# A change to a kernel

A Trainium2 kernel in raw Bass. Each change is traced through the code before it is run; then its result is given, and at the end why.

## The inputs

From the reference program:

~~~python
kernel_name = 'mk_flamingo_gated_d1_seqx_r8_b4b61e'
~~~

The reference program's inputs, by name, type and shape:

~~~text
x: float32 [16, 128, 128]
ctx_2048: float32 [16, 128, 256]
mask_BxS2_fk1: float32 [16, 128]
g_xattn: float32 [1]
g_ffn: float32 [1]
L0_xattn_W_src: float32 [256, 256]
L0_xattn_b_src: float32 [256]
L0_xattn_W_tgt: float32 [128, 128]
L0_xattn_b_tgt: float32 [128]
L0_xattn_W_out: float32 [128, 256]
L0_xattn_b_out: float32 [128]
L0_ffn_w1: float32 [8, 352, 128]
L0_ffn_w2: float32 [8, 128, 352]
L0_ffn_w3: float32 [8, 352, 128]
L0_ffn_new_w1: float32 [1, 352, 128]
L0_ffn_new_w2: float32 [1, 128, 352]
L0_ffn_new_w3: float32 [1, 352, 128]
L0_ffn_gate_weight: float32 [8, 128]
L0_ffn_new_gate_weight: float32 [1, 128]
L0_ffn_gate_bias: float32 [1]
~~~

## The kernel

This version passes the check below. Parts that the changes do not touch are left out, as marked.

~~~python
from contextlib import ExitStack
import concourse.bass as bass
from concourse import mybir
ALU = mybir.AluOpType
ACT = mybir.ActivationFunctionType
AX = mybir.AxisListType
F32 = mybir.dt.float32
BF16 = mybir.dt.bfloat16
I32 = mybir.dt.int32
F32R = mybir.dt.float32r
P = 128
NB = 16
D = 128
FC = 2
H, HD = 8, 16
HP = 32
UN = 4
NG = NB // UN
GT = UN * P
NE, HID = 9, 352
CH = [0, 128, 224]
NC = len(CH)
KH_POOL, KH_DVE = 1, 2
HH, RH = H // 2, P // 2
NT = 2 * NB + NE - 1
TR = 8
PARTS = [slice(0, 4), slice(4, 8), slice(8, 12), slice(12, 14), slice(14, 16)]
RW = D + 2
C_ID, C_WEIGHT = D, D + 1
CAP = NB * P + P
EARLY = (TR, TR)
TILES = EARLY + (NT - sum(EARLY),)
PACK, SHIFT = TR // 2, NE
NOWHERE = 1 << 20
SCALE = HD ** -0.5
MASKED = -1.0e30
LN_EPS = 1e-5
TOP_EPS = 1e-20
KNEE = 8.0
FLOOR = -88.72
STRETCH = 1024.0
CONSTS = {"ident": P, "head_rows": HH, "experts": NE, "rows_below": P, "first_rows": NE, "first_ids": 2 * UN, "nowhere": 1}
ROW_CONSTS = {"first_tiles": NE, "experts_upto": NE * NE, "tiles": NT, "digits": NT}
ROUNDER = 1.5 * 2.0 ** 23
NCTX, WARM = 3, 24
def build(nc, x, ctxT, mask, maskT, g2, consts, row_consts, w_srcT, b_src, w_tgtT, b_tgt, w_outT, b_out,
          w13T, w2T, gateT, gate_b, x_rows, y_rows, out):
    with ExitStack() as ctx:
        def sb(name, shape, dt=F32):
            return ctx.enter_context(nc.sbuf_tensor(name, shape, dt))
        def ps(name, shape):
            return ctx.enter_context(nc.psum_tensor(name, shape, F32))
        def sem(name):
            return ctx.enter_context(nc.semaphore(name))
# ... lines 55 to 85 left out
        GZ = UN * NE
# ... lines 87 to 92 left out
        both = sb("both", [P, UN, NE], BF16)
# ... lines 94 to 106 left out
        ids_in = sb("ids_in", [P, TR], I32)
        xg, xg_high, xg_low, ids, zero = sb("xg", [P, TR, RW]), sb("xg_high", [P, 2, P], F32R), sb("xg_low", [P, 2, P], F32R), sb("ids", [P, TR], I32), sb("zero", [P, 1], I32)
        flat = [t[:].rearrange("p a h t -> p (a h t)") for t in (probs, probsT)]
        gated, hid = (flat[0][:, i * 2 * HID:(i + 1) * 2 * HID].rearrange("p (r h) -> p r h", r=2) for i in range(2))
# ... lines 111 to 115 left out
        with ExitStack() as projections:
            mask_b, ctx_r, xn1, xn1T, kT = (projections.enter_context(nc.sbuf_tensor(n, shape, F32)) for n, shape in (
# ... lines 118 to 121 left out
        ps_a, ps_b = ps("ps_a", [P, GT]), ps("ps_b", [P, GT])
        bank = [score_ps[:, i // 2, UN * (i % 2):UN * (i % 2) + UN, :] for i in range(4)]
        bank += [pt_ps[:, 0, :, :], pt_ps[:, 1, :, :]]
        bank = [b.rearrange("p a t -> p (a t)") for b in bank] + [ps_a[:, :], ps_b[:, :]]
        ld_src, ld_first, ld_bias, ld_out, ld_mask, ld_gate, ld_row = (sem(n) for n in (
            "ld_src", "ld_first", "ld_bias", "ld_out", "ld_mask", "ld_gate", "ld_row"))
        ld_res = sem("ld_res")
        ones_set = sem("ones_set")
# ... lines 130 to 137 left out
        ld_y = [sem(f"ld_y{n}") for n in range(len(PARTS))]
        st_out = sem("st_out")
        dve_chain, act_chain, pool_set, table_chain = sem("dve_chain"), sem("act_chain"), sem("pool_set"), sem("table_chain")
        scaled_w = sem("scaled_w")
        stats1, var1, rstd1, ln1 = sem("stats1"), sem("var1"), sem("rstd1"), sem("ln1")
        scale1 = sem("scale1")
        xn1_turned, xn1_copied = sem("xn1_turned"), sem("xn1_copied")
        v_mm, k_mm, q_mm, r_mm = sem("v_mm"), sem("k_mm"), sem("q_mm"), sem("r_mm")
        v_done, k_done, q_done, r_done = sem("v_done"), sem("k_done"), sem("q_done"), sem("r_done")
        kh_pool, kh_dve, kh_act, res_done, bias_set = sem("kh_pool"), sem("kh_dve"), sem("kh_act"), sem("res_done"), sem("bias_set")
        v_set, scores, lessened, prob = (sem(n) for n in ("v_set", "scores", "lessened", "prob"))
        pt_a, pt_b, pt_copied, pv, o_copied = sem("pt_a"), sem("pt_b"), sem("pt_copied"), sem("pv"), sem("o_copied")
        o_turned, rdened, normed, ul_turned, ul_copied = (sem(n) for n in ("o_turned", "rdened", "normed", "ul_turned", "ul_copied"))
        o_mm, x2_done, eps_added, var2, rstd2, ln2 = (sem(n) for n in (
            "o_mm", "x2_done", "eps_added", "var2", "rstd2", "ln2"))
        lg_mm, lg_kept, lg_ready, sig_exp, route_chain = (sem(n) for n in (
            "lg_mm", "lg_kept", "lg_ready", "sig_exp", "route_chain"))
        ids_cast, ids_copied, kept, w_high, w_low = sem("ids_cast"), sem("ids_copied"), sem("kept"), sem("w_high"), sem("w_low")
        pad_set, chosen, ranked, ranks_kept, weighed, label_set, rows_known, table_set = (sem(n) for n in (
            "pad_set", "chosen", "ranked", "ranks_kept", "weighed", "label_set", "rows_known", "table_set"))
        x_turned, x_high, x_low, h1_mm, h3_mm, silu_done, hid_done = (sem(n) for n in (
            "x_turned", "x_high", "x_low", "h1_mm", "h3_mm", "silu_done", "hid_done"))
        hid_turned, hid_copied, y_mm, y_done, y_added = (sem(n) for n in ("hid_turned", "hid_copied", "y_mm", "y_done", "y_added"))
        block = ctx.enter_context(nc.Block())
        def turns(step):
            for k in range(NB + 1):
                step(k, k % UN, k // UN)
        def routed(k, r, at):
            group, rest = divmod(k - at, UN)
            return group if r == at % UN and 0 <= group < NG else None
        def on(k, lag):
            return 0 <= k - lag < NB
        def after(b, n):
            return b >= n
        def tile_turns(eng, step, between):
            for k in range(sum(EARLY)):
                step(k, k % TR, k // TR)
                between(k)
            with eng.Fori(sum(EARLY) // TR, NT // TR) as i:
                for r in range(TR):
                    step(i * TR + r, r, i)
            for k in range(NT, NT + 3):
                step(k, k % TR, k // TR)
        def has(k, lag):
            return not isinstance(k, int) or 0 <= k - lag < NT
        @block.sync
        def _(sp):
            def load_x(n):
                sp.dma_start(xs[:, n * UN:(n + 1) * UN, :], x[n * UN:(n + 1) * UN].rearrange("b t d -> t b d")).then_inc(ld_x[n], 16)
            def load_ctx(j):
                cols = slice(j * GT, (j + 1) * GT)
                sp.dma_start(ctx_r[:, j % NCTX, :, :], ctxT[:, :, cols]).then_inc(ld_ctx[j], 16)
            def load_mask(j):
                cols = slice(j * GT, (j + 1) * GT)
                sp.dma_start(mask_b[:, cols], mask[cols].partition_broadcast(P)).then_inc(ld_msk[j], 16)
            def load_w13(n):
                sp.dma_start(w13_low[:, 3 * n:3 * n + 3].bitcast(F32), w13T[3 * n:3 * n + 3].rearrange("e p a b -> p e a b")).then_inc(ld_w13[n], 16)
            load_x(0)
            load_ctx(0)
            sp.dma_start(w_src[:], w_srcT).then_inc(ld_src, 16)
            sp.dma_start(cst[:], consts).then_inc(ld_first, 16)
            sp.dma_start(w_tgt[:], w_tgtT).then_inc(ld_first, 16)
            load_mask(0)
            load_ctx(1)
            load_mask(1)
            load_x(2)
            load_ctx(2)
            load_mask(2)
            sp.dma_start(gate_w[:], gateT).then_inc(ld_gate, 16)
            sp.dma_start(gate_bb[:], gate_b.partition_broadcast(P)).then_inc(ld_gate, 16)
            load_w13(0)
            load_x(3)
            sp.wait_ge(r_mm, 2 + NG - NCTX)
            load_ctx(3)
            load_mask(3)
            load_w13(1)
# ... lines 214 to 250 left out
        def _(act):
# ... lines 252 to 259 left out
            def norm(j):
                act.wait_ge(rstd1, j + 1)
                if j >= 2:
                    act.wait_ge(xn1_turned, j - 1)
                for b in range(UN):
                    at = j * UN + b
                    last = nc.scalar.activation(xn1[:, j % 2, b, :], xs[:, at, :], ACT.Identity, scale=rs1[:, at:at + 1], bias=off1[:, at:at + 1])
                last.then_inc(ln1, 1)
            def high(e):
                act.wait_ge(ld_w13[e // 3], 16)
                nc.scalar.copy(w13_high[:, e], w13_low[:, e].bitcast(F32)).then_inc(w_high, 1)
            norm(0)
            def scale_out():
                act.wait_ge(ld_out, 2 * 16)
                nc.scalar.activation(tgates[:], gates[:], ACT.Tanh).then_inc(act_chain, 1)
                act.wait_ge(act_chain, 1)
                nc.scalar.activation(w_outg[:], w_out[:], ACT.Copy, scale=tgates[:, 0:1]).then_inc(scaled_w, 1)
            def scale_bias():
                act.wait_ge(ld_res, 16)
                nc.scalar.activation(b_resg[:], b_res[:], ACT.Copy, scale=tgates[:, 0:1]).then_inc(scaled_w, 1)
# ... lines 280 to 297 left out
            def exps(k, r, half):
                act.wait_ge(lessened, 2 * k + half + 1)
                if after(k, 2):
                    act.wait_ge(pt_b, k - 1)
                for h in range(half * UN, (half + 1) * UN):
                    last = nc.scalar.activation(probs[:, r % 2, h, :], score_ps[:, r % 2, h, :], ACT.Exp,
                                                bias=less[:, r % 2, h:h + 1])
                last.then_inc(prob, 1)
            def step(k, r, i):
                if on(k, 1):
                    b, q = k - 1, (r - 1) % 2
                    if after(b, 2):
                        act.wait_ge(pv, b - 1)
                    act.wait_ge(pt_a, b + 1)
                    nc.scalar.copy(probsT[:, q, 0:UN, :], pt_ps[:, 0, :, :]).then_inc(pt_copied, 1)
                    act.wait_ge(pt_b, b + 1)
                    nc.scalar.copy(probsT[:, q, UN:H, :], pt_ps[:, 1, :, :]).then_inc(pt_copied, 1)
                if on(k, 2) or on(k, 3):
                    turned_back(k)
                if on(k, 0):
                    exps(k, r, 0)
                if on(k, 1):
                    b = k - 1
                    act.wait_ge(pv, b + 1)
                    if after(b, 2):
                        act.wait_ge(o_turned, b - 1)
                    nc.scalar.copy(oT[:, (r - 1) % 2, :, :], ps_a[:, 0:2 * P].rearrange("p (a t) -> p a t", a=2)).then_inc(o_copied, 1)
                if on(k, 0):
                    exps(k, r, 1)
                if k < 2:
                    high(7 + k)
                if routed(k, r, 6) is not None:
                    sigmoid_exps(routed(k, r, 6))
            def sigmoid_exps(g):
                act.wait_ge(lg_ready, g + 1)
                if g >= 1:
                    act.wait_ge(weighed, g)
                nc.scalar.activation(sigs[:], logits[:], ACT.Exp, scale=-1.0).then_inc(sig_exp, 1)
            def turned_back(k):
                act.wait_ge(ul_turned, k - 1)
                if k >= 4:
                    act.wait_ge(o_mm, min(k - 3, NB))
                low, high = 0 if on(k, 2) else 1, 2 if on(k, 3) else 1
                nc.scalar.copy(ulT[:, k % 2, low:high, :], ps_b[:, low * P:high * P].rearrange("p (a t) -> p a t", a=high - low)).then_inc(ul_copied, 1)
            turns(step)
            nc.scalar.preload_act_table(ACT.Silu)
            def tile(k, r, i):
                if has(k, 0):
                    act.wait_ge(x_turned, k + 1)
                    if not isinstance(k, int) or k >= 2:
                        act.wait_ge(h3_mm, k - 1)
                    nc.scalar.copy(xg_high[:, r % 2, :], bank[6][:, 0:P]).then_inc(x_high, 1)
                if has(k, 1):
                    t, q = k - 1, (r - 1) % 2
                    act.wait_ge(h1_mm, t + 1)
                    if not isinstance(t, int) or t >= 2:
                        act.wait_ge(hid_done, t - 1)
                    nc.scalar.activation(gated[:, q, :], bank[q][:, 0:HID], ACT.Silu).then_inc(silu_done, 1)
                if has(k, 3):
                    t, place = k - 3, (r - 3) % TR
                    turn = i if r >= 3 else i - 1
                    act.wait_ge(y_mm, t + 1)
                    if not isinstance(k, int) or t >= TR:
                        act.wait_ge(st_y[place], turn * 16)
                    nc.scalar.activation(yt[:, place, :], bank[5][:, 0:D], ACT.Copy, scale=xg[:, place, C_WEIGHT:C_WEIGHT + 1]).then_inc(y_done, 1)
                if has(k, 2):
                    t, q = k - 2, r % 2
                    act.wait_ge(hid_turned, t + 1)
                    if not isinstance(t, int) or t >= 2:
                        act.wait_ge(y_mm, t - 1)
                    nc.scalar.copy(hidT[:, q, :, :], bank[4][:, 0:NC * P].rearrange("p (c t) -> p c t", c=NC)).then_inc(hid_copied, 1)
            def between(k):
                if k == 0:
                    turned_back(NB + 1)
                if k == 2:
                    turned_back(NB + 2)
                if k == 3:
                    sigmoid_exps(NG - 1)
                    nc.scalar.preload_act_table(ACT.Silu)
            tile_turns(act, tile, between)
        @block.gpsimd
        def _(pool):
# ... lines 380 to 389 left out
            def rstd(j):
                here = slice(j * UN, (j + 1) * UN)
                pool.wait_ge(var1, j + 1)
                nc.gpsimd.tensor_tensor(rs1[:, here], ve1[:, here], minus_half[:], ALU.pow).then_inc(scale1, 1)
                nc.gpsimd.tensor_tensor(less1[:, here], mv1[:, here, 0], minus_one[:], ALU.mult).then_inc(scale1, 1)
                pool.wait_ge(scale1, 2 * j + 2)
                nc.gpsimd.tensor_tensor(off1[:, here], less1[:, here], rs1[:, here], ALU.mult).then_inc(rstd1, 1)
# ... lines 397 to 412 left out
            def step(k, r, i):
                if on(k, 0):
                    if after(k, UN):
                        pool.wait_ge(pv, k - UN + 1)
                    nc.gpsimd.tensor_tensor(v_cur[:, r, :, 0:HD + 1], vals[:, k, :, :], factors[:, k:k + 1, :].to_broadcast([P, H, HD + 1]), ALU.mult).then_inc(v_set, 1)
                if on(k, 3):
                    rstd2_of(k - 3)
                for p in range(UN):
                    if routed(k, r, 2 * UN + 1 + min(p, 2)) is not None:
                        scatter(routed(k, r, 2 * UN + 1 + min(p, 2)), p)
                if on(k, 3):
                    keep(k - 3)
            def keep(b):
                par, place = b // UN % 2, b % UN
                pool.wait_ge(ln2, b + 1)
                nc.gpsimd.tensor_copy(stage[:, par, 1, place, 0:D], stage[:, par, 0, place, 0:D]).then_inc(kept, 1)
            def rstd2_of(b):
                q = b % 2
                pool.wait_ge(var2, b + 1)
                nc.gpsimd.tensor_scalar(ve2[:, q:q + 1], mv2[:, q, 1:2], LN_EPS, None, ALU.add).then_inc(eps_added, 1)
                pool.wait_ge(eps_added, b + 1)
                nc.gpsimd.tensor_tensor(rs2[:, q:q + 1], ve2[:, q:q + 1], minus_half[:, 0:1], ALU.pow).then_inc(rstd2, 1)
            def scatter(g, p):
                par = g % 2
                pool.wait_ge(label_set, g + 1)
                if g == 0 and p == 0:
                    pool.wait_ge(st_pad, 2 * 16)
                pool.wait_ge(kept, g * UN + p + 1)
                for c in range(2):
                    pool.indirect_dma_start(x_rows[:, :], bass.IndirectOffsetOnAxis(ap=slot[:, par, c, p:p + 1], axis=0), stage[:, par, c, p, :], None,
                                            bounds_check=last_slot, oob_is_err=False).then_inc(st_rows[p] if g < NG - 1 else st_last[p], 16)
            pool.wait_ge(v_done, NG + 1)
# ... lines 445 to 449 left out
            def tile(k, r):
                pool.wait_ge(ids_cast, k + 1)
                nc.gpsimd.tensor_tensor(ids[:, r:r + 1], ids_in[:, r:r + 1], zero[:], ALU.add).then_inc(ids_copied, 1)
                pool.wait_ge(ids_copied, k + 1)
                pool.wait_ge(y_done, k + 1)
                pool.indirect_dma_start(y_rows[:, :], bass.IndirectOffsetOnAxis(ap=ids[:, r:r + 1], axis=0), yt[:, r, :], None,
                                        bounds_check=last_row, oob_is_err=False).then_inc(st_y[r], 16)
            rstd2_of(NB - 2)
# ... lines 458 to 470 left out
        def _(dve):
            links = [0]
            def link(ins):
                links[0] += 1
                ins.then_inc(dve_chain, 1)
                dve.wait_ge(dve_chain, links[0])
# ... lines 477 to 480 left out
            def stats(j):
                dve.wait_ge(ld_x[j], 16)
                for b in range(j * UN, (j + 1) * UN):
                    nc.vector.bn_stats(st1[:, b, :], xs[:, b, :]).then_inc(stats1, 1)
                dve.wait_ge(stats1, (j + 1) * UN)
                for b in range(j * UN, (j + 1) * UN):
                    last = nc.vector.bn_aggr(mv1[:, b, :], st1[:, b, :])
                link(last)
                here = slice(j * UN, (j + 1) * UN)
                nc.vector.tensor_scalar(ve1[:, here], mv1[:, here, 1], LN_EPS, None, ALU.add).then_inc(var1, 1)
            def mask_bias(j):
                cols = slice(j * GT, (j + 1) * GT)
                nc.vector.tensor_scalar(bias_b[:, cols], mask_b[:, cols], 0.0, MASKED, ALU.is_equal, ALU.mult).then_inc(bias_set, 1)
            def from_consts():
                dve.wait_ge(ld_mask, 16)
                dve.wait_ge(ld_first, 2 * 16)
                nc.vector.tensor_copy(factors[:, :, 0:HD], mask_t[:].unsqueeze(2).to_broadcast([P, NB, HD]))
                nc.vector.tensor_scalar(factors[:, :, HD:HD + 1], mask_t[:].unsqueeze(2), 0.0, None, ALU.not_equal).then_inc(bias_set, 1)
                nc.vector.tensor_copy(rows_below[:], part["rows_below"])
                nc.vector.tensor_copy(placed[:, 1, UN, :], part["first_rows"])
                nc.vector.memset(reach[:], 0.0)
                nc.vector.memset(used[:], 0.0)
                nc.vector.memset(experts_packed[:, NT // PACK:], 0)
            stats(0)
            dve.wait_ge(ld_bias, 3 * 16)
            def low(e):
                dve.wait_ge(w_high, e + 1)
                nc.vector.tensor_tensor(w13_low[:, e], w13_low[:, e].bitcast(F32), w13_high[:, e].bitcast(F32), ALU.subtract).then_inc(w_low, 1)
            def spread(j):
                dve.wait_ge(k_done, j + 2)
                for h in range(KH_POOL, KH_DVE):
                    last = nc.vector.tensor_scalar(kheads[:, h, j * GT:(j + 1) * GT], kT[:, j % 2, :], head_rows[:, h:h + 1], None, ALU.mult)
                last.then_inc(kh_dve, 1)
            for j in range(NG):
                r, here, cols = j % 2, slice(j * UN, (j + 1) * UN), slice(j * GT, (j + 1) * GT)
                dve.wait_ge(v_mm, j + 1)
                nc.vector.tensor_tensor(vals[:, here, :, 0:HD], bank[0].rearrange("p (b h d) -> p b h d", b=UN, h=H),
                                        b_val[:].rearrange("p (h d) -> p h d", h=H).unsqueeze(1).to_broadcast([P, UN, H, HD]), ALU.add).then_inc(v_done, 1)
                if j == 0:
# ... lines 520 to 523 left out
                dve.wait_ge(kh_act, j + 1)
                nc.vector.scalar_tensor_tensor(kT[:, r, :], bank[1], b_key[:, 0:1], mask_b[:, cols], ALU.add, ALU.mult).then_inc(k_done, 1)
                dve.wait_ge(q_mm, j + 1)
                nc.vector.scalar_tensor_tensor(qT[:, cols], bank[2], b_qry[:, 0:1], mask_b[:, cols], ALU.add, ALU.mult).then_inc(q_done, 1)
                mask_bias(j)
                if j == 0:
# ... lines 530 to 534 left out
                dve.wait_ge(r_mm, j + 3)
                nc.vector.tensor_tensor(xs[:, here, :], bank[3].rearrange("p (b d) -> p b d", b=UN), xs[:, here, :], ALU.add).then_inc(r_done, 1)
                if j + 1 < NG:
                    spread(j)
# ... lines 539 to 541 left out
            LINKS = {"clamp": 1, "keys": 4, "choose": 3, "weigh": 4, "place": 2}
            def route_link(g, stage_name, ins):
                route_links[stage_name] = route_links.get(stage_name, 0) + 1
                before = sum(n for name, n in LINKS.items() if list(LINKS).index(name) < list(LINKS).index(stage_name))
                ins.then_inc(route_chain, 1)
                dve.wait_ge(route_chain, g * sum(LINKS.values()) + before + route_links[stage_name])
            def clamp(g):
                route_links.clear()
                dve.wait_ge(lg_kept, g + 1)
                nc.vector.tensor_scalar(logits[:, 0:GZ], z[:], FLOOR, None, ALU.max).then_inc(lg_ready, 1)
                route_link(g, "clamp", nc.vector.tensor_scalar(key[:].rearrange("p b e -> p (b e)"), z[:], FLOOR, KNEE, ALU.max, ALU.min))
                assert route_links["clamp"] == LINKS["clamp"]
            def make_keys(g):
                route_links.clear()
                dve.wait_ge(sig_exp, g + 1)
                route_link(g, "keys", nc.vector.tensor_scalar(sigs[:], sigs[:], 1.0, None, ALU.add))
                route_link(g, "keys", nc.vector.reciprocal(sigs[:], sigs[:]))
                knee = sigs[:, GZ:GZ + 1]
                route_link(g, "keys", nc.vector.tensor_scalar(over[:], sigs[:, 0:GZ], knee, knee, ALU.max, ALU.subtract))
                flat_key = key[:].rearrange("p b e -> p (b e)")
                route_link(g, "keys", nc.vector.scalar_tensor_tensor(flat_key, over[:], STRETCH, flat_key, ALU.mult, ALU.add))
                assert route_links["keys"] == LINKS["keys"]
# ... lines 564 to 578 left out
            def of_choices(v):
                return v.unsqueeze(1).to_broadcast([P, 2, GZ])
            flat_choices, flat_of, flat_slots = (t[:].rearrange("p c b e -> p c (b e)") for t in (choices, chosen_of, slots_of))
            def weigh(g):
# ... lines 583 to 591 left out
                nc.vector.scalar_tensor_tensor(stage[:, g % 2, :, :, C_WEIGHT], sel_sig[:], tgates[:, 1:2], total[:].unsqueeze(1).to_broadcast([P, 2, UN]),
                                               ALU.mult, ALU.mult).then_inc(weighed, 1)
                nc.vector.tensor_scalar(stage[:, g % 2, :, :, C_ID], part["first_ids"].rearrange("p (c b) -> p c b", c=2), 2.0 * UN * g, None, ALU.add)
                assert route_links["weigh"] == LINKS["weigh"]
            def place_rows(g):
                route_links.clear()
                dve.wait_ge(ranks_kept, g + 1)
                ranked_row = placed[:, g % 2, 0:UN, :].rearrange("p b e -> p (b e)")
                route_link(g, "place", nc.vector.tensor_tensor(flat_slots, flat_choices, of_choices(ranked_row), ALU.mult))
                route_link(g, "place", nc.vector.tensor_reduce(slot_f[:], slots_of[:], AX.X, ALU.add))
                assert route_links["place"] == LINKS["place"]
            def label_rows(g):
                nc.vector.tensor_copy(slot[:, g % 2], slot_f[:]).then_inc(label_set, 1)
            def maxima(k, r, half):
                here = slice(half * UN, (half + 1) * UN)
                dve.wait_ge(scores, 2 * k + half + 1)
                nc.vector.tensor_reduce(less[:, r % 2, here], score_ps[:, r % 2, here, :], AX.X, ALU.max, negate=True).then_inc(lessened, 1)
            def unturn(b, q):
                dve.wait_ge(o_turned, b + 1)
                turned = ps_b[:, 0:2 * P].rearrange("p (h c) -> p h c", h=H)
                nc.vector.reciprocal(rden[:, q, :], turned[:, :, HD]).then_inc(rdened, 1)
                dve.wait_ge(rdened, b + 1)
                if b >= 2:
                    dve.wait_ge(ul_turned, b - 1)
                nc.vector.tensor_tensor(upd[:, q, :].rearrange("p (h d) -> p h d", h=H), turned[:, :, 0:HD],
                                        rden[:, q, :].unsqueeze(2).to_broadcast([P, H, HD]), ALU.mult).then_inc(normed, 1)
            def norm2(b):
                q, par, place = b % 2, b // UN % 2, b % UN
                dve.wait_ge(rstd2, b + 1)
                if b >= 2 * UN:
                    dve.wait_ge(st_rows[place], (b // UN - 1) * 32)
                nc.vector.scalar_tensor_tensor(stage[:, par, 0, place, 0:D], xs[:, b, :], mv2[:, q, 0:1], rs2[:, q:q + 1].to_broadcast([P, D]),
                                               ALU.subtract, ALU.mult).then_inc(ln2, 1)
            def logits_of(g):
                dve.wait_ge(lg_mm, g * UN + UN)
                nc.vector.tensor_tensor(z[:].rearrange("p (b e) -> p b e", b=UN), ps_b[:, 3 * P:3 * P + GZ].rearrange("p (b e) -> p b e", b=UN),
                                        gate_bb[:].unsqueeze(1).to_broadcast([P, UN, NE]), ALU.add).then_inc(lg_kept, 1)
            def keep_ranks(g):
                dve.wait_ge(ranked, g + 1)
                nc.vector.tensor_tensor(placed[:, g % 2], ps_b[:, 3 * P + GZ:3 * P + 2 * GZ + NE].rearrange("p (b e) -> p b e", e=NE),
                                        placed[:, (g + 1) % 2, UN:UN + 1, :].to_broadcast([P, UN + 1, NE]), ALU.add).then_inc(ranks_kept, 1)
            def second(b):
                q = b % 2
                if b == 0:
                    dve.wait_ge(res_done, NG)
                dve.wait_ge(o_mm, b + 1)
                nc.vector.tensor_tensor(xs[:, b, :], ps_b[:, 2 * P:3 * P], xs[:, b, :], ALU.add).then_inc(x2_done, 1)
                dve.wait_ge(x2_done, b * 2 + 1)
                nc.vector.bn_stats(st2[:, q, :], xs[:, b, :]).then_inc(x2_done, 1)
                dve.wait_ge(x2_done, b * 2 + 2)
                if b >= 2:
                    dve.wait_ge(ln2, b - 1)
                nc.vector.bn_aggr(mv2[:, q, :], st2[:, q, :]).then_inc(var2, 1)
            def step(k, r, i):
                if on(k, 0):
                    maxima(k, r, 0)
                if on(k, 2):
                    unturn(k - 2, r % 2)
                if on(k, 3):
                    norm2(k - 3)
                if on(k, 0):
                    maxima(k, r, 1)
                if 2 + k < NE:
                    low(2 + k)
                if routed(k, r, UN + 3) is not None:
                    make_keys(routed(k, r, UN + 3))
                if routed(k, r, 2 * UN) is not None:
                    weigh(routed(k, r, 2 * UN))
                if k == 3 * UN + 1:
                    table_counts(0)
                if k == 3 * UN + 2:
                    table_rows(0)
                if on(k, 2):
                    dve.wait_ge(o_mm, k - 1)
                    if routed(k, r, UN + 2) is not None:
                        logits_of(routed(k, r, UN + 2))
                    if routed(k, r, 2 * UN) is not None:
                        keep_ranks(routed(k, r, 2 * UN))
                    second(k - 2)
                if routed(k, r, UN + 3) is not None:
                    choose(routed(k, r, UN + 3))
                if routed(k, r, 2 * UN) is not None:
                    place_rows(routed(k, r, 2 * UN))
                    label_rows(routed(k, r, 2 * UN))
                if routed(k, r, UN + 2) is not None:
                    clamp(routed(k, r, UN + 2))
            table_links = [0]
            def table_link(ins):
                table_links[0] += 1
                ins.then_inc(table_chain, 1)
                dve.wait_ge(table_chain, table_links[0])
            def table_span(n):
                return TILES[n], slice(0, TILES[n]), [1, TILES[n], NE]
            def table_counts(n):
                tiles, first, by_expert = table_span(n)
# ... lines 687 to 691 left out
                table_link(nc.vector.scalar_tensor_tensor(tile_count[:], in_tiles[:], ROUNDER, part["first_tiles"][0:1], ALU.add, ALU.subtract))
                table_link(nc.vector.tensor_tensor(tiles_of[:], tile_count[:], used[:, 0:NE], ALU.subtract))
                table_link(nc.vector.tensor_tensor(upto[:], part["experts_upto"][0:1].rearrange("p (e f) -> p e f", e=NE),
                                                   tiles_of[:].unsqueeze(1).to_broadcast([1, NE, NE]), ALU.mult))
                table_link(nc.vector.tensor_reduce(end[:], upto[:], AX.X, ALU.add))
                nc.vector.scalar_tensor_tensor(jump[:], used[:, 1:NE + 1], float(CAP // P), tile_count[:], ALU.add, ALU.subtract)
                table_link(nc.vector.tensor_tensor(passed[:, first], part["tiles"][0:1, first].unsqueeze(2).to_broadcast(by_expert),
                                                   end[:].unsqueeze(1).to_broadcast(by_expert), ALU.is_ge))
            def table_rows(n):
                tiles, first, by_expert = table_span(n)
                at = sum(TILES[:n])
                packs = slice(at // PACK, (at + tiles) // PACK)
                table_link(nc.vector.tensor_tensor(jumped[:, first], passed[:, first], jump[:].unsqueeze(1).to_broadcast(by_expert), ALU.mult))
                nc.vector.tensor_reduce(expert_f[:, first], passed[:, first], AX.X, ALU.add)
                table_link(nc.vector.tensor_reduce(row_f[:, first], jumped[:, first], AX.X, ALU.add))
                nc.vector.scalar_tensor_tensor(digits[:, first], expert_f[:, first], NE - 1.0, part["digits"][0:1, first], ALU.min, ALU.mult)
                table_link(nc.vector.scalar_tensor_tensor(row_f[:, first], row_f[:, first], used[:, 0:1], part["tiles"][0:1, first], ALU.add, ALU.add))
                nc.vector.tensor_scalar(row_of[:, at:at + tiles], row_f[:, first], float(NE * CAP // P), float(P), ALU.min, ALU.mult).then_inc(rows_known, 1)
                table_link(nc.vector.tensor_reduce(packed_f[:, packs], digits[:, first].rearrange("p (n d) -> p n d", d=PACK), AX.X, ALU.add))
                nc.vector.tensor_copy(experts_packed[:, packs], packed_f[:, packs]).then_inc(table_set, 1)
            def table_used(n):
                tiles, first, by_expert = table_span(n)
                table_link(nc.vector.tensor_scalar(reach[:, 1:NE + 1], end[:], float(tiles), None, ALU.min))
                if n:
                    table_link(nc.vector.tensor_tensor(step_of[:], reach[:, 1:NE + 1], reach[:, 0:NE], ALU.subtract))
                    table_link(nc.vector.tensor_tensor(used[:, 0:NE], used[:, 0:NE], step_of[:], ALU.add))
                else:
                    table_link(nc.vector.tensor_tensor(used[:, 0:NE], reach[:, 1:NE + 1], reach[:, 0:NE], ALU.subtract))
            turns(step)
            unturn(NB - 1, 1)
            def tile(k, r, i):
                if has(k, 0):
                    dve.wait_ge(x_high, k + 1)
                    if not isinstance(k, int) or k >= 2:
                        dve.wait_ge(h3_mm, k - 1)
                    nc.vector.tensor_tensor(xg_low[:, r % 2, :], bank[6][:, 0:P], xg_high[:, r % 2, :].bitcast(F32), ALU.subtract).then_inc(x_low, 1)
                if has(k, 1):
                    t, q = k - 1, (r - 1) % 2
                    dve.wait_ge(silu_done, t + 1)
                    dve.wait_ge(h3_mm, t + 1)
                    if not isinstance(t, int) or t >= 2:
                        dve.wait_ge(hid_turned, t - 1)
                    nc.vector.tensor_tensor(hid[:, q, :], gated[:, q, :], bank[2 + q][:, 0:HID], ALU.mult).then_inc(hid_done, 1)
                if has(k, 3):
                    t, place = k - 3, (r - 3) % TR
                    turn = i if r >= 3 else i - 1
                    dve.wait_ge(ld_tile[place], turn * 16 + 16)
                    if not isinstance(k, int) or t >= TR:
                        dve.wait_ge(st_y[place], turn * 16)
                    nc.vector.tensor_copy(ids_in[:, place:place + 1], xg[:, place, C_ID:C_ID + 1]).then_inc(ids_cast, 1)
            def between(k):
                if k == 0:
                    norm2(NB - 2)
                    table_used(0)
                if k == 1:
                    second(NB - 1)
                if k == 2:
                    norm2(NB - 1)
                    table_counts(1)
                    logits_of(NG - 1)
                    clamp(NG - 1)
                if k == 3:
                    table_rows(1)
                if k == 4:
                    make_keys(NG - 1)
# ... lines 757 to 775 left out
        def _(pe):
            pe.wait_ge(ones_set, 1)
            for n in range(WARM):
                nc.tensor.matmul(bank[5], ones[:], ones[:].unsqueeze(1).to_broadcast([P, UN, P]), start=True, stop=True)
            pe.wait_ge(ld_src, 16)
            for j in range(NG):
# ... lines 782 to 784 left out
                for b in range(UN):
                    for f in range(FC):
                        last = nc.tensor.matmul(bank[0][:, b * P:(b + 1) * P], ctx_r[:, here, f, b * P:(b + 1) * P], w_src[:, f, D:2 * D],
                                                start=(f == 0), stop=(f == FC - 1))
                last.then_inc(v_mm, 1)
# ... lines 790 to 797 left out
                for f in range(FC):
                    last = nc.tensor.matmul(bank[1], w_src[:, f, 0:D], ctx_r[:, here, f, :], start=(f == 0), stop=(f == FC - 1))
                last.then_inc(k_mm, 1)
                pe.wait_ge(xn1_copied, j + 2)
                pe.wait_ge(q_done, j + 1)
                nc.tensor.matmul(bank[2], w_tgt[:], xn1T[:, r, :], start=True, stop=True).then_inc(q_mm, 1)
                pe.wait_ge(scaled_w, 1)
                pe.wait_ge(r_done, j + 1)
                for b in range(UN):
                    last = nc.tensor.matmul(bank[3][:, b * P:(b + 1) * P], xn1T[:, r, b * P:(b + 1) * P], w_outg[:, 0, :], start=True, stop=True)
                last.then_inc(r_mm, 1)
            def score_products(k, r, pair, half):
                rows, heads = slice(half * RH, (half + 1) * RH), slice(2 * pair, 2 * pair + 2)
                nc.tensor.matmul(score_ps[:, r % 2, half * HH + 2 * pair:half * HH + 2 * pair + 2, :], qT[rows, k * P:(k + 1) * P],
                                 kheads[rows, heads, k * P:(k + 1) * P], start=(pair == 0), stop=False, tile_position=(half * RH, 0),
                                 skip_group_check=True)
            def score_bias(k, r, half):
                rows = slice(half * RH, (half + 1) * RH)
                nc.tensor.matmul(score_ps[:, r % 2, half * HH:(half + 1) * HH, :], share[rows, :],
                                 bias_b[rows, k * P:(k + 1) * P].unsqueeze(1).to_broadcast([RH, HH, P]),
                                 start=False, stop=True, tile_position=(half * RH, 0), skip_group_check=True).then_inc(scores, 1)
            def step(k, r, i):
                if k == 0:
                    pe.wait_ge(q_done, NG + 1)
                if k == 1:
                    pe.wait_ge(r_done, NG + 1)
                if isinstance(k, int) and k == UN:
                    pe.wait_ge(kh_pool, NG + 2)
                    pe.wait_ge(kh_dve, NG)
                    pe.wait_ge(kh_act, NG + 2)
                    pe.wait_ge(bias_set, 1 + NG)
                if on(k, 0):
                    if after(k, 2):
                        pe.wait_ge(prob, 2 * k - 2)
                    for pair in range(2):
                        for half in range(2):
                            score_products(k, r, pair, half)
                    for half in range(2):
                        score_bias(k, r, half)
                if on(k, 2):
                    turn_out(k - 2)
                if on(k, 1):
                    b, q = k - 1, (r - 1) % 2
                    for half, done in enumerate((pt_a, pt_b)):
                        pe.wait_ge(prob, 2 * b + half + 1)
                        if after(b, 1):
                            pe.wait_ge(pt_copied, b * 2 - 1 + half)
                        for h in range(UN):
                            last = nc.tensor.transpose(pt_ps[:, half, h, :], probs[:, q, half * UN + h, :], ident)
                        last.then_inc(done, 1)
                if on(k, 2) or on(k, 3):
                    turn_rows(k)
                if on(k, 1):
                    b, q, place = k - 1, (r - 1) % 2, (r - 1) % UN
                    pe.wait_ge(v_set, b + 1)
                    if after(b, 1):
                        pe.wait_ge(o_copied, b)
                    for h in range(H):
                        pe.wait_ge(pt_copied, b * 2 + 1 + h // UN) if h % UN == 0 else None
                        row = HP * (h % UN)
                        last = nc.tensor.matmul(ps_a[row:row + HP, (h // UN) * P:(h // UN + 1) * P], v_cur[:, place, h, :], probsT[:, q, h, :],
                                                start=True, stop=True, tile_position=(0, row))
                    last.then_inc(pv, 1)
                if on(k, 2) or on(k, 3):
                    gate_and_out(k)
            def rank(g):
                pe.wait_ge(chosen, g + 1)
                sel, at = both[:].rearrange("p b e -> p (b e)"), 3 * P + GZ
                nc.tensor.matmul(ps_b[:, at:at + GZ], rows_below[:], sel, start=True, stop=False, skip_group_check=True)
                for n in range(1, UN):
                    nc.tensor.matmul(ps_b[:, at + n * NE:at + GZ], ones[:], sel[:, 0:(UN - n) * NE], start=False, stop=(n == UN - 1), skip_group_check=True)
                for b in range(UN):
                    last = nc.tensor.matmul(ps_b[:, at + GZ:at + GZ + NE], ones[:], both[:, b, :], start=(b == 0), stop=(b == UN - 1), skip_group_check=True)
                last.then_inc(ranked, 1)
            def keep_busy(free_bank, times):
                for n in range(times):
                    nc.tensor.matmul(bank[free_bank], ones[:], ones[:].unsqueeze(1).to_broadcast([P, UN, P]), start=True, stop=True)
            def turn_out(b):
                if b == NB - 2:
                    keep_busy(2 * (b % 2), 3)
                pe.wait_ge(o_copied, b + 1)
                if b >= 1:
                    pe.wait_ge(x2_done, (b - 1) * 2 + 1)
                for a in range(2):
                    last = nc.tensor.transpose(ps_b[:, a * P:(a + 1) * P], oT[:, b % 2, a, :], ident)
                last.then_inc(o_turned, 1)
            def turn_rows(k):
                if on(k, 2):
                    if k >= 3 * UN and k % UN == 0:
                        keep_busy(2 * ((k - 1) % 2), 8 if k < NB else 5)
                    pe.wait_ge(normed, k - 1)
                    if routed(k, k % UN, 2 * UN) is not None:
                        rank(routed(k, k % UN, 2 * UN))
                    last = nc.tensor.transpose(ps_b[:, 0:P], upd[:, k % 2, :], ident)
                if on(k, 3):
                    b = k - 3
                    pe.wait_ge(ln2, b + 1)
                    if not on(k, 2):
                        pe.wait_ge(x2_done, NB * 2 - 1)
                    last = nc.tensor.transpose(ps_b[:, P:2 * P], stage[:, b // UN % 2, 0, b % UN, 0:D], ident)
                last.then_inc(ul_turned, 1)
            def gate_and_out(k):
                pe.wait_ge(ul_copied, k - 1)
                if on(k, 3):
                    at = 3 * P + (k - 3) % UN * NE
                    nc.tensor.matmul(ps_b[:, at:at + NE], ulT[:, k % 2, 1, :], gate_w[:], start=True, stop=True).then_inc(lg_mm, 1)
                if on(k, 2):
                    nc.tensor.matmul(ps_b[:, 2 * P:3 * P], ulT[:, k % 2, 0, :], w_outg[:, 1, :], start=True, stop=True).then_inc(o_mm, 1)
            pe.wait_ge(v_done, NG + 1)
            pe.wait_ge(k_done, NG + 1)
            pe.wait_ge(kh_pool, 2 + 2)
            pe.wait_ge(kh_dve, 2)
            pe.wait_ge(kh_act, 2 + 2)
            pe.wait_ge(bias_set, 1 + 2)
            pe.wait_ge(ld_gate, 2 * 16)
            turns(step)
            turn_out(NB - 1)
            pe.wait_ge(table_set, 1)
            pe.wait_ge(w_low, NE)
            pe.wait_ge(ld_w2, 16)
            early, late, unpacked = pe.alloc_register("early"), pe.alloc_register("late"), {}
            def unpack_next(i, n):
                pe.reg_load(late if n % 2 else early, experts_packed[0:1, bass.ds(i * 2 + n, 1)])
            def expert(at):
                if at not in unpacked:
                    pack = pe.snap(early if 0 <= at < PACK else late, min_val=0, max_val=SHIFT ** PACK - 1)
                    unpacked[at] = pe.snap(pack // SHIFT ** (at % PACK) % SHIFT)
                return unpacked[at]
            def hidden(dst, q, e, a):
                def of(w):
                    return w[:, bass.ds(e, 1), a, :].rearrange("p o h -> p (o h)")
                nc.tensor.matmul(dst[:, 0:HID], xg_low[:, q, :], of(w13_high), start=True, stop=False)
                nc.tensor.matmul(dst[:, 0:HID], xg_high[:, q, :], of(w13_low), start=False, stop=False)
                return nc.tensor.matmul(dst[:, 0:HID], xg_high[:, q, :], of(w13_high), start=False, stop=True)
            unpack_next(0, 0)
            def tile(k, r, i):
                if r == 0:
                    unpacked.clear()
                if has(k, 0):
                    if r % PACK == PACK - 1:
                        if isinstance(k, int) and r == TR - 1:
                            pe.wait_ge(table_set, i + 2)
                        unpack_next(i, r // PACK + 1)
                    pe.wait_ge(ld_tile[r], i * 16 + 16)
                    if not isinstance(k, int) or k >= 1:
                        pe.wait_ge(x_low, k)
                    nc.tensor.transpose(bank[6][:, 0:P], xg[:, r, 0:D], ident).then_inc(x_turned, 1)
                if has(k, 1):
                    t, q = k - 1, (r - 1) % 2
                    e = expert(r - 1)
                    pe.wait_ge(x_low, t + 1)
                    if not isinstance(t, int) or t >= 2:
                        pe.wait_ge(hid_done, t - 1)
                    hidden(bank[q], q, e, 0).then_inc(h1_mm, 1)
                    hidden(bank[2 + q], q, e, 1).then_inc(h3_mm, 1)
                if has(k, 3):
                    t3, q3 = k - 3, (r - 3) % 2
                    e3 = expert(r - 3)
                    pe.wait_ge(hid_copied, t3 + 1)
                    if not isinstance(t3, int) or t3 >= 1:
                        pe.wait_ge(y_done, t3)
                    for c in range(NC):
                        last = nc.tensor.matmul(bank[5][:, 0:D], hidT[:, q3, c, :], w2[:, bass.ds(e3, 1), c, :].rearrange("p o d -> p (o d)"),
                                                start=(c == 0), stop=(c == NC - 1))
                    last.then_inc(y_mm, 1)
                if has(k, 2):
                    t2, q2 = k - 2, r % 2
                    pe.wait_ge(hid_done, t2 + 1)
                    if not isinstance(t2, int) or t2 >= 1:
                        pe.wait_ge(hid_copied, t2)
                    for c, c0 in enumerate(CH):
                        last = nc.tensor.transpose(bank[4][:, c * P:(c + 1) * P], hid[:, q2, c0:c0 + P], ident)
                    last.then_inc(hid_turned, 1)
            def between(k):
# ... lines 972 to 982 left out
                if k == 6:
                    rank(NG - 1)
            tile_turns(pe, tile, between)
def kernel(x, ctx_2048, mask_BxS2_fk1, g_xattn, g_ffn, L0_xattn_W_src, L0_xattn_b_src, L0_xattn_W_tgt, L0_xattn_b_tgt,
# ... lines 987 to 991 left out
    def split(a):
        return a.reshape(-1, P, a.shape[1]).transpose(1, 0, 2)
    ew1 = np.concatenate([L0_ffn_w1, L0_ffn_new_w1], axis=0)
    ew2 = np.concatenate([L0_ffn_w2, L0_ffn_new_w2], axis=0)
# ... lines 996 to 999 left out
    parts = {
        "ident": np.eye(P),
        "head_rows": (np.arange(P)[:, None] // HD % HH == np.arange(HH)) * SCALE,
        "experts": np.arange(NE),
        "first_tiles": ROUNDER + np.arange(NE) * (CAP // P),
        "experts_upto": (np.arange(NE)[None, :] <= np.arange(NE)[:, None]).reshape(-1),
        "tiles": np.arange(NT),
        "first_rows": np.arange(NE) * CAP,
        "first_ids": (np.arange(UN) * 2 + np.arange(2)[:, None]).reshape(1, -1) + np.arange(P)[:, None] * 2 * NB,
        "nowhere": NOWHERE + np.arange(P)[:, None],
        "digits": np.tile(float(SHIFT) ** np.arange(PACK), NT // PACK),
        "rows_below": np.arange(P)[:, None] < np.arange(P)[None, :],
    }
    consts = np.concatenate([np.broadcast_to(parts[n], (P, w)) for n, w in CONSTS.items()], axis=1).astype(np.float32)
# ... lines 1014 to 1035 left out
    args = [nc.dram_tensor(k, v.shape, mybir.dt.from_np(v.dtype), kind="ExternalInput").ap() for k, v in arrays.items()]
    out = nc.dram_tensor("out_0", (NB, P, D), F32, kind="ExternalOutput").ap()
    x_rows = nc.dram_tensor("x_rows", (NE * CAP + P, RW), F32).ap()
    y_rows = nc.dram_tensor("y_rows", (2 * NB * P, D), F32).ap()
    build(nc, *args, x_rows, y_rows, out)
    r = run_bass_kernel_spmd(nc, [arrays], core_ids=[0])
    return r.results[0]["out_0"]
~~~

## The check

Each version is built for the chip and then run in the instruction-level simulator with its race detector on. The run must end, and the outputs must be finite and agree with the reference within bounds. A version can fail by a data race, a semaphore race, a deadlock, NaN or inf, wrong values, a read of memory that it has not written, or a refusal by the build. The simulator fills memory that was never written with NaN and refuses most reads of bytes that still belong to an earlier tile. The race detector takes semaphore waits and drains, with what follows from them, as order. Queue order serves between TensorE's matmuls and transposes, except in the row-tile case below; on another engine it does not order a compute instruction's write after an earlier compute instruction's read, whatever the distance. It also counts as data races, when nothing orders them, two engines on one PSUM bank and 32-partition quadrant, reads included; two matmuls from different row tiles of one tiling mode into one bank and quadrant; and two Pool instructions in which different Q7 cores both read or both write the same 16 partitions, the cores being counted from each operand's start partition. A wait on an engine's compute instruction covers its earlier compute instructions. Most reads of SBUF or PSUM bytes last written under another tensor's name are refused, padding included.

## Change 1, to the kernel above

~~~diff
--- before.py
+++ after.py
@@ -178,6 +178,8 @@
                     step(i * TR + r, r, i)
             for k in range(NT, NT + 3):
                 step(k, k % TR, k // TR)
+        def rounds_on_dve(k):
+            return isinstance(k, int) and k == 4
         def has(k, lag):
             return not isinstance(k, int) or 0 <= k - lag < NT
         @block.sync
@@ -342,7 +344,7 @@
             turns(step)
             nc.scalar.preload_act_table(ACT.Silu)
             def tile(k, r, i):
-                if has(k, 0):
+                if has(k, 0) and not rounds_on_dve(k):
                     act.wait_ge(x_turned, k + 1)
                     if not isinstance(k, int) or k >= 2:
                         act.wait_ge(h3_mm, k - 1)
@@ -721,6 +723,10 @@
             unturn(NB - 1, 1)
             def tile(k, r, i):
                 if has(k, 0):
+                    if rounds_on_dve(k):
+                        dve.wait_ge(x_turned, k + 1)
+                        dve.wait_ge(h3_mm, k - 1)
+                        nc.vector.tensor_copy(xg_high[:, r % 2, :], bank[6][:, 0:P]).then_inc(x_high, 1)
                     dve.wait_ge(x_high, k + 1)
                     if not isinstance(k, int) or k >= 2:
                         dve.wait_ge(h3_mm, k - 1)
@@ -858,6 +864,8 @@
                         last = nc.tensor.matmul(ps_a[row:row + HP, (h // UN) * P:(h // UN + 1) * P], v_cur[:, place, h, :], probsT[:, q, h, :],
                                                 start=True, stop=True, tile_position=(0, row))
                     last.then_inc(pv, 1)
+                if on(k, 2) and routed(k, r, 2 * UN) is not None:
+                    rank(routed(k, r, 2 * UN))
                 if on(k, 2) or on(k, 3):
                     gate_and_out(k)
             def rank(g):
@@ -886,8 +894,6 @@
                     if k >= 3 * UN and k % UN == 0:
                         keep_busy(2 * ((k - 1) % 2), 8 if k < NB else 5)
                     pe.wait_ge(normed, k - 1)
-                    if routed(k, k % UN, 2 * UN) is not None:
-                        rank(routed(k, k % UN, 2 * UN))
                     last = nc.tensor.transpose(ps_b[:, 0:P], upd[:, k % 2, :], ident)
                 if on(k, 3):
                     b = k - 3
~~~

### Trace

1. The hunks, in order:
- `rounds_on_dve(k)`: new helper, true only for Python integer `k == 4`.
- ACT `tile`: the copy `bank[6]` → `xg_high`, its waits on `x_turned` and `h3_mm`, and its `x_high` increment are skipped at tile 4.
- DVE `tile`: at tile 4 it does that copy, with `x_turned`, `h3_mm` and `x_high`.
- PE `step`: `rank(g)` is called after the pv matmuls, before `gate_and_out(k)`; it writes `ps_b` columns from 3P+GZ, waits on `chosen`, increments `ranked`.
- PE `turn_rows`: `rank` is removed from between the `normed` wait and the first transpose.

2. Which tiles are altered? `tile_turns` calls integer k for 0..15 and 40..42, and a loop expression between them. Only k=4, r=4 matches on both engines, so exactly one copy is made for tile 4.

3. Can two producers of `x_high` mix? ACT adds 1..4 for tiles 0..3, and DVE has already passed `dve.wait_ge(x_high, 4)` in tile 3. DVE then makes it 5. ACT's next increment is tile 5, behind `x_turned >= 6`. PE's transpose of tile 5 sits behind `pe.wait_ge(x_low, 5)`, and that increment is by DVE after `x_high >= 5`. Hence 5 can come only from DVE, and 6 is ordered after it.

4. `xg_high` slot 0 at tile 4: the last reader is PE's `hidden` of tile 2, covered by `dve.wait_ge(h3_mm, 3)`. The subtraction reads the slot after `x_high >= 5`, so the same-engine read has its semaphore. PE's reads of tile 4 wait on `x_low >= 5`. ACT's next write of slot 0, tile 6, waits on `h3_mm >= 5`, past tile 4. `bank[6]` is written by the transpose before `x_turned` 5 and overwritten only after `x_low` 5.

5. Legality of the copy: VectorE reads one PSUM input in fp32 and writes SBUF; DVE already writes an F32R tile in `xg_low`. The operand is allowed. DVE's wait for h3_mm 3 is met in PE step 3, before the transpose of tile 4, so no cycle arises.

6. `rank` trips: `routed(k, r, 8)` is non-None at k=8, 12, 16, for g=0, 1, 2; `on(k, 2)` holds at all three. g=3 stays in the `between` call. GZ=36, so it writes columns 420..464 of `ps_b`, a single 2 KiB bank, on all quadrants.

7. Who uses this bank around the new place? At k=8 PE now runs `turn_rows(8)`: it waits `normed >= 7`, transposes into `ps_b[:, 0:P]` and `ps_b[:, P:2 * P]`, and increments `ul_turned` to 7. ACT's `turned_back(8)` waits `act.wait_ge(ul_turned, 7)` and reads `ps_b[:, low * P:high * P]`, columns 0..255. Question: is that read finished before `rank(0)` writes?

8. PE waits between `ul_turned` and `rank(0)`: `v_set >= 8` (Pool), `o_copied >= 7`, `pt_copied >= 15` and `>= 16`, then `chosen >= 1`. ACT makes `o_copied` 7 in its step 7. In ACT step 8 the two `pt_copied` copies precede `turned_back(8)`, so 16 says nothing about the later read. `chosen` for g=0 comes from `choose(0)`, called in DVE step 7; its body is left out, but DVE's step 8 `unturn` (which gives `normed` 7) follows it in program order, so it does not depend on ACT's `turned_back(8)`. The wait that covers the read, `pe.wait_ge(ul_copied, k - 1)`, opens `gate_and_out` and comes after `rank`.

9. The other direction: does ACT wait for `rank`? `turned_back(8)` waits only on `ul_turned >= 7` and `o_mm >= 5`; both are earlier than `rank(0)`. The PE write and the ACT read of one bank in all quadrants are therefore unordered. The columns differ, but the Trainium skill's PSUM page says an access collides per bank and quadrant, at any address, and raises an error. In the old place the ACT read of step k could not begin until the later transposes had signalled `ul_turned`.

10. The same holds at k=12 and k=16. Elsewhere: DVE's `keep_ranks` still waits on `ranked`, and `unturn`'s reads ended before `normed`. The accumulation in `rank` stays contiguous on PE, so its `start` flags clear no open group. No deadlock: `chosen` needs nothing from later PE work.

11. Forecast: tile 4's handover to DVE is fully ordered. The moved `rank` writes `ps_b` while ACT's `turned_back` may read that bank, with no wait either way; the race detector should report a PSUM bank conflict, first at k=8.

Verdict before the run: it fails with a data race (chance of passing: 3 in 100).

### Result

The version failed with a data race.

~~~text
PsumBankConflict: PSUM bank conflict (core 0): Activation READ(ps_b) and the earlier PE WRITE(ps_b) both use PSUM bank 7, partitions 0-31, and nothing orders them: the earlier instruction is PE instruction #328 and engine Activation is only synchronized with PE instructions through #312.
Prior Instruction I-3277 :  PE Matmult out=[dt.float32@ps_b_set+456:[[512, 128], [1, 9]]] in=[dt.bfloat16@both_set+27:[[36, 128], [1, 9]], dt.bfloat16@ones_set:[[128, 128], [1, 128]]] start_tensor_calc=False stop_tensor_calc=True tile_size=(128, 128) tile_position=(0, 0)  update:S[ranked]++1
Current Instruction I-804 : ACT TensorCopy wait:S[o_mm]>=5 out=[dt.float32@ulT_set:[[512, 128], [1, 256]]] in=[dt.float32@ps_b_set:[[512, 128], [1, 256]]]  update:S[ul_copied]++1
~~~

## Trying a fix

Steps 7 to 9 found it: the PE write at `ps_b+456` reading `both+27` is the last matmul of `rank(0)`; ACT's `o_mm>=5` marks `turned_back(8)`. Bank 7 needs `ul_copied >= k - 1` before the moved `rank`, which also covers k=12 and 16.

~~~diff
--- before.py
+++ after.py
@@ -866,4 +866,5 @@
                     last.then_inc(pv, 1)
                 if on(k, 2) and routed(k, r, 2 * UN) is not None:
+                    pe.wait_ge(ul_copied, k - 1)
                     rank(routed(k, r, 2 * UN))
                 if on(k, 2) or on(k, 3):
~~~

`turned_back` runs once per step from k=2, so `ul_copied` reaches 7, 11 and 15 at the three calls, each after its read of `ps_b`. That copy needs only `pt_a`, `pt_b`, `ul_turned` and older counts, all signalled earlier on PE, so no cycle arises. DVE reads the bank again only after `o_mm`. The remaining risk is the DVE rounding copy of tile 4, which the first error kept from running; its counts appear ordered. Chance of passing: 92 in 100.

The patched version passed the check.

The run confirms that `pe.wait_ge(ul_copied, k - 1)` cures the fault and that the version with tile 4's copy on DVE also passes; the patched version was not run on a chip. Both halves of the change stay. At k=8, 12 and 16 `rank` now starts only after ACT's `turned_back` of that step has ended. `gate_and_out` repeats the same wait there, already met. Neither half was run alone.

## Why change 1 failed

The rule is the message's and also the Trainium skill's PSUM page: two engines that access one bank and quadrant with no order between them can collide whatever the columns. The page adds what a collision does: error 1004, and mostly wrong data for the reader. Before the change `rank` stood ahead of the transposes that signal `ul_turned`, so the ACT read of that step could not start until `rank` had ended. No order exists in the failing version, so the two can also meet on a chip (not run).

The trace in hindsight. Steps 7 to 9 decided it. Step 8's independence of `chosen` rests partly on the left-out body of `choose`, though the report does not need it. The message settles the pair and the first place, k=8. Step 10's claim for k=12 and k=16 follows from the same lines, but the failing run stopped before them. Steps 2 to 5, on tile 4's copy, are supported by the patched version, which keeps that copy and passes in the simulator.

To carry over. When a PSUM write is moved past a semaphore increment that frees another engine to read the same bank and quadrant, check that the two are still ordered, even if the columns are disjoint: either the write comes after a wait that covers the read, or the read comes after a wait that covers the write.
